# A change to a kernel

A Trainium2 kernel in raw Bass. Each change is traced through the code before it is run; then its result is given, and at the end why.

## The inputs

From the reference program:

~~~python
kernel_name = 'mk_lm_tower_d1_tok_ids768_r4_644d17'
~~~

The reference program's inputs, by name, type and shape:

~~~text
x: int32 [32, 256]
L0_tok_embedding: float32 [8000, 192]
L0_tok_pos_enc: float32 [256, 192]
L0_tok_ln_g: float32 [4, 192]
L0_tok_ln_b: float32 [4, 192]
L0_tok_Win: float32 [4, 384, 192]
L0_tok_b_in: float32 [4, 384]
L0_tok_convw: float32 [4, 192, 4]
L0_tok_convb: float32 [4, 192]
L0_tok_Wd: float32 [4, 192, 192]
L0_tok_bd: float32 [4, 192]
L0_tok_WB: float32 [4, 192, 192]
L0_tok_bB: float32 [4, 192]
L0_tok_WC: float32 [4, 192, 192]
L0_tok_bC: float32 [4, 192]
L0_tok_Wout: float32 [4, 192, 192]
L0_tok_bout: float32 [4, 192]
L0_attn_wq: float32 [192, 192]
L0_attn_bq: float32 [192]
L0_attn_wk: float32 [192, 192]
L0_attn_bk: float32 [192]
L0_attn_wv: float32 [192, 192]
L0_attn_bv: float32 [192]
L0_attn_wo: float32 [192, 192]
L0_attn_bo: float32 [192]
L0_ffn_weight_t: int8 [192, 192]
L0_ffn_bias: float32 [192]
~~~

## The kernel

This version passes the check below. Parts that the changes do not touch are left out, as marked.

~~~python
from contextlib import ExitStack
import numpy as np
import concourse.bass as bass
from concourse import mybir
F32 = mybir.dt.float32
I32 = mybir.dt.int32
U32 = mybir.dt.uint32
BF16 = mybir.dt.bfloat16
ALU = mybir.AluOpType
ACT = mybir.ActivationFunctionType
AX = mybir.AxisListType.X
P = 128
D = 192
HI, LO = 128, 64
S = 256
# ... lines 16 to 19 left out
Z_H, Z_LC, B_PAD, B_H, C_H, Z_COLS = 0, 128, 256, 448, 576, 704
B_LOW = (B_PAD + 64, B_PAD)
# ... lines 22 to 30 left out
def wait(eng, sem, value):
    if isinstance(value, int) and value <= 0:
        return
    eng.wait_ge(sem, value)
def build(nc, tokens, embedding, pos_enc, w_uv_d, w_z_d, w_o_d, gain_d, vec_d, bout, w_qkv_d, b_qkv_d, w_out_d,
          b_out_d, w_ffn_d, b_ffn_d, rope_d, out):
    L = w_uv_d.shape[1]
# ... lines 38 to 42 left out
    with ExitStack() as ctx:
# ... lines 44 to 47 left out
        def sem(name):
            return ctx.enter_context(nc.semaphore(name))
# ... lines 50 to 82 left out
        sums = sa("sums", [P, 2, UV_COLS])
# ... lines 84 to 88 left out
        w_z = sa("w_z", [P, 2, 2, Z_COLS], F32R)
        w_z_rest = sa("w_z_rest", [P, 2, 2, Z_COLS], F32R)
        ucr_h = sa("ucr_h", [P, 2, 2 * S], F32R)
        ucr_l = sa("ucr_l", [P, 2, 2 * S], F32R)
        ucr_r = sa("ucr_r", [P, 2, 2 * S], F32R)
# ... lines 94 to 110 left out
        cb_l = sa("cb_l", [P, 2, S])
        hc_h = sa("hc_h", [P, 2 * S])
        hc_l = sa("hc_l", [P, S])
        ysb = sa("ysb", [P, 2, CT])
        layers_memory.close()
        rows_memory.close()
        xs1 = sb("xs1", [P, 2, 2, 2 * D], F32R)
        h1_t = sb("h1_t", [P, 2, 3, P], F32R)
        st2 = sb("st2", [P, 4, 6])
        mv2 = sb("mv2", [P, 4, 2])
        lnt2 = sb("lnt2", [P, 3, 4])
        rstd2 = sb("rstd2", [P, 4])
        mx = sb("mx", [P, 2, 2, H])
        o_sum = sb("o_sum", [P, 2, H])
        qk_rows = sb("qk_rows", [P, 2, 2, 2 * D])
        parts = sb("parts", [P, 2, 2, 2, H, HS], F32R)
        v_rows = sb("v_rows", [P, 2, 2, D])
        v_aug = sb("v_aug", [P, 2, 2, H, 2 * DH])
        rot = sb("rot", [P, 2, 2 * H, 2, R])
        mx_t = sb("mx_t", [H, 2, S], F32R)
        q_t = sb("q_t", [P, 2, H // 2, S], F32R)
        k_t = sb("k_t", [P, 2, H // 2, S], F32R)
        probs = sb("probs", [P, 2, 2, 4 * S])
        o_t = sb("o_t", [P, 3 * S])
        o_rows = sb("o_rows", [P, 2, D])
        or_t = sb("or_t", [P, 2 * S])
        xn2 = sb("xn2", [P, 2, D])
        xq = sb("xq", [P, 2, D], BF16)
        xq_t = sb("xq_t", [P, 2 * S], BF16)
        y_out = sb("y_out", [P, 2, 2, D])
        banks = [ps(f"banks{i}") for i in range(4)]
        (B_UH, B_ZH, B_BH, B_BL, B_VH, B_UVL, B_ZCL, B_CH) = [banks[i // 2][:, i % 2, :] for i in range(8)]
        B_T = (B_BH, B_BL, B_CH)
        B_O = (B_UH, B_ZH)
        s_w = sem("s_w")
        s_tok = sem("s_tok")
        s_ident = sem("s_ident")
        s_identr = sem("s_identr")
        s_ones = sem("s_ones")
        s_pad = sem("s_pad")
        s_zero = sem("s_zero")
        s_nbd = sem("s_nbd")
        s_tokstep = sem("s_tokstep")
        s_tokT = sem("s_tokT")
        s_idx = sem("s_idx")
        s_idx4 = sem("s_idx4")
        s_emb = [sem(f"s_emb{k}") for k in range(FIRST)]
        s_pos = sem("s_pos")
        s_wo = sem("s_wo")
        s_layer = [sem(f"s_layer{l}") for l in range(L)]
        gain_spread = sem("gain_spread")
        sums_step = sem("sums_step")
        sums_ready = sem("sums_ready")
        means_done = sem("means_done")
        w_centred = sem("w_centred")
        w_biased = sem("w_biased")
        w_rounded = sem("w_rounded")
        w_split = sem("w_split")
        mean_spread = sem("mean_spread")
        qkv_means = sem("qkv_means")
        qkv_centred = sem("qkv_centred")
        qkv_rounded = sem("qkv_rounded")
        qkv_split = sem("qkv_split")
        x_loaded = sem("x_loaded")
        stats_done = sem("stats_done")
        var_ready = sem("var_ready")
        ln_step = sem("ln_step")
        rstd_ready = sem("rstd_ready")
        xs_rounded = sem("xs_rounded")
        xs_ready = sem("xs_ready")
        t_done = sem("t_done")
        ht_ready = sem("ht_ready")
        uh_done = sem("uh_done")
        ul_done = sem("ul_done")
        uv_done = sem("uv_done")
        u_saved = sem("u_saved")
        tap_first_h = sem("tap_first_h")
        tap_first_l = sem("tap_first_l")
        taps = sem("taps")
        uc_rounded = sem("uc_rounded")
# ... lines 191 to 196 stand in the diff
        decay_ready = sem("decay_ready")
        b_done = sem("b_done")
        c_done = sem("c_done")
        inp_step = sem("inp_step")
        scan_step = sem("scan_step")
        hc_step = sem("hc_step")
        o_done = sem("o_done")
        y_copied = sem("y_copied")
        x_biased = sem("x_biased")
        x_updated = sem("x_updated")
        s_out = [sem(f"s_out{k}") for k in range(2)]
        s_w2 = sem("s_w2")
        s_const = sem("s_const")
        s_identb = sem("s_identb")
        mt_placed = [sem(f"mt_placed{k}") for k in range(2)]
        names = """stats2_done var2_ready ln2_step rstd2_ready xs1_rounded xn1_ready t1_done h1_ready qk_done qk_saved roped hi_ready parts_ready v_done v_saved
            v_placed tr_done tr_saved s_done max_done mt_done mt_saved st_done exp_done av_done
            ot_saved or_done o_step o_ready ott_done ott_saved wo_done x1_biased x1_ready xn2_ready
            q_step xq_ready xt_done xt_saved ff_done x2_biased y_ready""".split()
        (stats2_done, var2_ready, ln2_step, rstd2_ready, xs1_rounded, xn1_ready, t1_done, h1_ready, qk_done, qk_saved, roped, hi_ready, parts_ready, v_done, v_saved,
         v_placed, tr_done, tr_saved, s_done, max_done, mt_done, mt_saved, st_done, exp_done, av_done,
         ot_saved, or_done, o_step, o_ready, ott_done, ott_saved, wo_done, x1_biased, x1_ready, xn2_ready,
         q_step, xq_ready, xt_done, xt_saved, ff_done, x2_biased, y_ready) = [sem(name) for name in names]
        def half(b):
            return slice(b * LO, (b + 1) * LO)
        def tile_of(c, k):
            return bass.ds((c * CT + k) * D, D)
        def steps(eng, step):
            LEAD = 6
            for l in range(L):
                for k in range(LEAD):
                    m = l * NCH + k
                    step(lambda lag, m=m: item(m - lag), l, k)
                last = NCH - (4 if l == 0 else 2)
                with eng.Fori(0, (last - LEAD) // 2) as j:
                    for s in range(2):
                        base = LEAD + s
                        step(lambda lag, l=l, base=base, j=j: (
                            l * NCH + base - lag + 2 * j, l, base - lag + 2 * j, (base - lag) % 2), l, None)
                for m in range(l * NCH + last, (l + 1) * NCH):
                    step(lambda lag, m=m: item(m - lag), l, m - l * NCH)
            for m in range(ITEMS, ITEMS + 3):
                step(lambda lag, m=m: item(m - lag), L, m - ITEMS)
        def item(n):
            return (n, n // NCH, n % NCH, n % 2) if 0 <= n < ITEMS else None
        def first_of_layer(it):
            return isinstance(it[0], int) and it[2] == 0
        def ahead(n, k):
            return min(n + k, ITEMS) if isinstance(n, int) else n + k
        PREP_SUMS, PREP_MEANS, PREP_CENTRE, PREP_ROUND, PREP_SPLIT = 2, 3, 4, 5, 5
        PREP_LATER = 10
        QKV_MEANS, QKV_CENTRE, QKV_ROUND, QKV_SPLIT = (3, 4), (4, 5), 14, 15
        QKV_COLS = ((0, 2 * D), (2 * D, 3 * D))
        def prepared(l, k, place):
            return l + 1 if k == place + (PREP_LATER if l == 0 else 0) and l + 1 < L else None
        SEQ = NT // 2
        LEAD2 = 10
        EARLY = 2
        def steps2(eng, step):
            for m in range(EARLY, LEAD2):
                step(lambda lag, m=m: m if lag is None else seq(m - lag))
            with eng.Fori(0, (SEQ - LEAD2) // 2) as j:
                for s in range(2):
                    step(lambda lag, s=s, j=j: LEAD2 + s + 2 * j if lag is None else (
                        LEAD2 + s - lag + 2 * j, (LEAD2 + s - lag) % 2))
            for m in range(SEQ, SEQ + 7):
                step(lambda lag, m=m: m if lag is None else seq(m - lag))
        def seq(n):
            return (n, n % 2) if 0 <= n < SEQ else None
        def rows_of(n, k):
            return bass.ds((2 * n + k) * D, D)
        B_W, B_S, B_ST, B_OT, B_OT2 = (B_VH, B_UVL), (B_BH, B_BL), (B_UH, B_ZH), B_ZCL, B_CH
        B_SS, B_SST = banks[1][:], banks[0][:]
        B_H1, B_H2, B_MT, B_QK, B_OR, B_V, B_OTT, B_FF, B_WO = (
            B_W[1], B_W[0], B_W[0], (B_W[0], B_W[1]), (B_W[1], B_W[0]), B_W[0], B_W[1], B_W[1], B_W[1])
        B_HEADS = [B_W[k] for k in (0, 1, 0, 1, 0, 0)]
        B_XT = B_OT2[:, S:2 * S]
        block = ctx.enter_context(nc.Block())
        @block.sync
        def _(sp):
# ... lines 277 to 291 left out
            for k, (lo, hi) in enumerate(((0, P), (P, D))):
# ... lines 293 to 322 left out
        def _(pool):
# ... lines 324 to 343 left out
            for n in range(FIRST):
                wait(pool, s_idx4, n + 1)
                gather(n, n, n % 2)
                if n == 1:
                    for k, value in enumerate((EPS, -0.5, 1.5)):
# ... lines 349 to 358 left out
            def split_weights(l):
# ... lines 360 to 364 left out
                for k in range(2):
                    nc.gpsimd.tensor_tensor(w_z_rest[:, s, k, :], raw_z[:, k, :], w_z[:, s, k, :].bitcast(F32),
# ... lines 367 to 496 left out
                    add_rows(0, b_out, x1_biased)
                    inverse_deviation2(1)
                    rounded_there(1, seq(1))
                    round_rows2(seq(1))
                    attention_constants()
                elif l == L and k == 2:
                    for t in range(2):
                        rotate(seq(0), t)
                    for t in range(2):
                        pool.wait_ge(hi_ready, t + 1)
                        low_parts(0, t)
                    pool.wait_ge(xn1_ready, 2)
                    add_rows(1, b_out, x1_biased)
            steps(pool, step)
            def step2(at):
                inverse_deviation2(at(None))
                rounded_there(at(None), at(0))
                if at(1) is not None:
                    rotate(at(1), 0)
                round_rows2(at(0))
                it = at(3)
                if it is not None:
                    n, s = it
                    wait(pool, v_saved, n + 1)
                    wait(pool, av_done, 3 * (n - 1))
                    nc.gpsimd.tensor_tensor(
                        v_aug[:, s, :, :, 0:DH], v_rows[:, s].rearrange("p k (h d) -> p k h d", d=DH),
                        b_qkv[:, 2 * D:3 * D].rearrange("p (h d) -> p h d", d=DH)[:, None].broadcast_to([P, 2, H, DH]),
                        ALU.add).then_inc(v_placed, 1)
                it = at(1)
                if it is not None:
                    n, s = it
                    rotate(it, 1)
                    for t in range(2):
                        wait(pool, hi_ready, 2 * n + t + 1)
                        if t == 1 and at(0) is not None:
                            wait(pool, xn1_ready, at(0)[0] + 1)
                        low_parts(s, t)
                it = at(0)
                if it is not None:
                    n, s = it
                    if at(1) is None:
                        wait(pool, xn1_ready, n + 1)
                    add_rows(n, b_out, x1_biased)
                it = at(6)
                if it is not None:
                    n, s = it
                    wait(pool, xn2_ready, n + 1)
                    add_rows(n, b_ffn, x2_biased)
            steps2(pool, step2)
        @block.tensor
        def _(pe):
            pe.wait_ge(s_ident, 2)
            pe.wait_ge(s_tokstep, 4)
            nc.tensor.transpose(B_ZH[:, 0:NT], tok_n[:], ident[0:NT, 0:NT]).then_inc(s_tokT, 1)
            pe.wait_ge(s_ones, 1)
            pe.wait_ge(s_identr, 1)
            def means(l):
                pe.wait_ge(s_layer[l], W_LAYER)
                pe.wait_ge(gain_spread, 2)
                nc.tensor.matmul(B_VH[:, 0:UV_COLS], gain_rows[:, 0, :], raw_uv[:, 0, :], start=True, stop=False)
                nc.tensor.matmul(B_VH[:, 0:UV_COLS], gain_rows[0:LO, 1, :], raw_uv[0:LO, 1, :], start=False, stop=True)
                for g in range(3):
                    c = slice(g * P, (g + 1) * P)
                    o = B_VH[:, UV_COLS + g:UV_COLS + g + 1]
                    nc.tensor.matmul(o, raw_uv[:, 0, c], gain[:, l, 0, 1:2], start=True, stop=False)
                    last = nc.tensor.matmul(o, raw_uv[0:LO, 1, c], gain[0:LO, l, 1, 1:2], start=False, stop=True)
                last.then_inc(means_done, 1)
            def means_of_sums(l):
                pe.wait_ge(mean_spread, 1)
                pe.wait_ge(sums_ready, 2 * l)
                nc.tensor.matmul(B_ZCL[:, 0:UV_COLS], gain_rows[:, 0, :], sums[:, 0, :], start=True, stop=True)
                for g in range(3):
                    last = nc.tensor.matmul(B_ZCL[:, UV_COLS + g:UV_COLS + g + 1], sums[:, 1, g * P:(g + 1) * P],
                                            ones[:, 0:1], start=True, stop=True)
                last.then_inc(means_done, 1)
            def uv_product(l, col, out):
                c, s = slice(col, col + HI), l % 2
                passes = ((w_uv[:, s, 0, c], ht[0]), (w_uv[:, s, 1, c], ht[1]), (w_uv[:, s, 2, c], ht[2]),
                          (w_uv_rest[:, s, 0, c], ht[0]), (w_uv_rest[:, s, 1, c], ht[1]))
# ... lines 577 to 598 stand in the diff
                n, l, c, s = it
                if first_of_layer(it):
                    pe.wait_ge(w_split, 4 * (l + 1))
                wait(pe, ht_ready, n + 1)
                wait(pe, sv_l_ready, n)
                uv_product(l, UV_L, B_UVL).then_inc(ul_done, 1)
                wait(pe, sv_ready, n)
                uv_product(l, UV_V, B_VH).then_inc(uv_done, 1)
                wait(pe, x_updated, n - 2)
                uv_product(l, UV_H, B_UH).then_inc(uh_done, 1)
            def z_c(it, centred):
                if it is None:
                    return
# ... lines 612 to 623 stand in the diff
                n, l, c, s = it
                wait(pe, xs_ready, n + 1)
                wait(pe, inp_step, 2 * (n - 2))
                for g in range(3):
                    if g == 2:
                        wait(pe, hc_step, 2 * (n - 2) - 1)
                    for k in range(CT):
                        last = nc.tensor.transpose(B_T[g][:, k * P:(k + 1) * P].bitcast(F32R),
                                                   xs[:, k, g * P:(g + 1) * P], identr[:])
                last.then_inc(t_done, 1)
            def rows(it):
                if it is None:
                    return
                n, l, c, s = it
                if first_of_layer(it) and l == 0:
                    pe.wait_ge(s_wo, 16 * (1 + L))
                wait(pe, sv_ready, n + 1)
                wait(pe, x_updated, n)
                wait(pe, tap_first_h, ahead(n, 3))
                def out(k, y):
                    return B_O[k // 2][:, 2 * D + k % 2:2 * D + k % 2 + 1] if y else (
                        B_O[k // 2][:, (k % 2) * D:(k % 2 + 1) * D])
                def high(k):
                    return slice(k * P, (k + 1) * P)
                def low(k):
                    return slice((k % 2) * P, (k % 2 + 1) * P)
                for k in range(CT):
                    if k == 2:
                        wait(pe, dh_ready, ahead(n, 2))
                    nc.tensor.matmul(out(k, False), sv_h[:, s, high(k)], w_o[:, l, 0, :], start=(k % 2 == 0), stop=False,
                                     skip_group_check=True)
                wait(pe, hc_step, 2 * (n + 1))
                for k in range(CT):
                    nc.tensor.matmul(out(k, True), hc_h[:, high(k)], ones[:, 0:1], start=False, stop=False,
                                     skip_group_check=True)
                for k in (0, 2, 1, 3):
                    nc.tensor.matmul(out(k, False), sv_l[half(k // 2), s, low(k)], w_o[half(k // 2), l, 1, :],
                                     start=False, stop=True, skip_group_check=True)
                for k in (0, 2, 1, 3):
                    last = nc.tensor.matmul(out(k, True), hc_l[half(k // 2), low(k)], ones[half(k // 2), 0:1],
                                            start=False, stop=True, skip_group_check=True)
                last.then_inc(o_done, 1)
            def b_c(it):
                if it is None:
# ... lines 668 to 676 stand in the diff
                pe.wait_ge(mean_spread, 1)
                nc.tensor.matmul(B_ZCL[:, 0:hi - lo], gain_rows[:, 0, :], raw_qkv[:, 0, lo:hi], start=True, stop=False)
                nc.tensor.matmul(B_ZCL[:, 0:hi - lo], gain_rows[0:LO, 1, :], raw_qkv[0:LO, 1, lo:hi], start=False,
                                 stop=True).then_inc(qkv_means, 1)
            means(0)
            def rows_turned(src, dst, idn):
                for k in range(2):
                    nc.tensor.transpose(dst[:, k * P:(k + 1) * P], src[:, k, 0:HI], idn)
                for k in range(2):
                    last = nc.tensor.transpose(dst[0:LO, S + k * P:S + (k + 1) * P], src[:, k, HI:D], idn)
                return last
            def both_rows_times(turned, w, cols, dst):
                for k in range(2):
                    nc.tensor.matmul(dst[:, k * D:(k + 1) * D], turned[:, k * P:(k + 1) * P], w[:, 0, cols],
                                     start=(k == 0), stop=False, skip_group_check=True)
                for k in range(2):
                    last = nc.tensor.matmul(dst[:, k * D:(k + 1) * D], turned[0:LO, S + k * P:S + (k + 1) * P],
                                            w[0:LO, 1, cols], start=False, stop=True, skip_group_check=True)
                return last
            def turn_heads(it, g):
                if it is None:
                    return
                n, s = it
                wait(pe, parts_ready, 2 * (n + 1))
                for o in range(2):
                    for t in range(2):
                        last = nc.tensor.transpose(B_HEADS[g][:, (2 * o + t) * P:(2 * o + t + 1) * P].bitcast(F32R),
                                                   parts[:, s, t, o, 2 * g:2 * g + 2, :].rearrange("p h d -> p (h d)"),
                                                   identr[:])
                last.then_inc(tr_done, 1)
            def scores(it, g):
                if it is None:
                    return
                n, s = it
                wait(pe, tr_saved, 6 * n + g + 1)
                wait(pe, max_done, 6 * n + g)
                for t in range(2):
                    for j in range(2):
                        q = slice(HS * j, HS * j + HS)
                        last = nc.tensor.matmul(B_S[j][:, t * S:(t + 1) * S], q_t[q, s, g, t * P:(t + 1) * P],
                                                k_t[q, s, g, :], start=True, stop=True)
                last.then_inc(s_done, 1)
            def scores_t(it, g):
                if it is None:
                    return
                n, s = it
                wait(pe, mt_placed[s], 16 * (n - s) + 32)
                wait(pe, exp_done, 6 * n + g)
                for t in range(2):
                    for j in range(2):
                        q = slice(HS * j, HS * j + HS)
                        last = nc.tensor.matmul(B_ST[j][:, t * S:(t + 1) * S], k_t[q, s, g, t * P:(t + 1) * P],
                                                q_t[q, s, g, :], start=True, stop=True)
                last.then_inc(st_done, 1)
            def values(it, p):
                if it is None:
                    return
                n, s = it
                wait(pe, exp_done, 6 * n + 2 * p + 2)
                wait(pe, v_placed, n + 1)
                if p == 0:
                    wait(pe, ot_saved, n)
                bank, c = ((B_OT, 0), (B_OT, S), (B_OT2, 0))[p]
                for t in range(2):
                    for h in range(4):
                        last = nc.tensor.matmul(bank[32 * h:32 * h + 32, c:c + S], v_aug[:, s, t, 4 * p + h, :],
                                                probs[:, (s + p) % 2, h // 2,
                                                      (2 * (h % 2) + t) * S:(2 * (h % 2) + t + 1) * S],
                                                start=(t == 0), stop=(t == 1), skip_group_check=True)
                last.then_inc(av_done, 1)
            def turn_max(it):
                if it is None:
                    return
                n, s = it
                wait(pe, max_done, 6 * (n + 1))
                for t in range(2):
                    last = nc.tensor.transpose(B_MT[0:H, t * P:(t + 1) * P], mx[:, s, t, :], ident[:])
                last.then_inc(mt_done, 1)
            X1_PARTS = [(t_, g_) for t_ in range(2) for g_ in range(3)]
            def turn_x1(it, second):
# ... lines 757 to 760 left out
                for k, (t_, g_) in enumerate(X1_PARTS[4:] if second else X1_PARTS[:4]):
# ... lines 762 to 764 left out
            def qkv_product(t_, cols, dst):
                passes = ((0, w_qkv[:, 0, cols]), (1, w_qkv[:, 1, cols]), (2, w_qkv[:, 2, cols]),
                          (0, w_qkv_rest[:, 0, cols]), (1, w_qkv_rest[:, 1, cols]))
                for k, (g_, w) in enumerate(passes):
                    last = nc.tensor.matmul(dst, h1_t[:, t_, g_, :], w, start=(k == 0), stop=(k == len(passes) - 1))
                return last
            def project_qk(it, t):
# ... lines 772 to 775 left out
                qkv_product(t, slice(0, 2 * D), B_QK[t][:, 0:2 * D]).then_inc(qk_done, 1)
            def project_v(it):
# ... lines 778 to 780 left out
                for t in range(2):
                    last = qkv_product(t, slice(2 * D, 3 * D), B_V[:, t * D:(t + 1) * D])
# ... lines 783 to 798 left out
            def project_o(it):
# ... lines 800 to 803 left out
                both_rows_times(or_t, w_out, slice(0, D), B_WO).then_inc(wo_done, 1)
# ... lines 805 to 810 left out
            def feed_forward(it):
# ... lines 812 to 815 left out
                both_rows_times(xq_t, w_ffn, slice(0, D), B_FF).then_inc(ff_done, 1)
# ... lines 817 to 820 left out
            def step(at, l, k):
                first = l == L and k == 2
# ... lines 823 to 827 left out
                if first:
# ... lines 829 to 833 left out
                if first:
                    project_qk(seq(0), 0)
                b_c(at(3))
                if first:
# ... lines 838 to 912 left out
        def _(act):
# ... lines 914 to 918 left out
            def round_weights(l):
                s = l % 2
                wait(act, c_done, (l - 1) * NCH)
                act.wait_ge(s_layer[l], W_LAYER)
                for k in range(2):
                    act.activation(w_z[:, s, k, :], raw_z[:, k, :], ACT.Identity).then_inc(w_rounded, 1)
# ... lines 925 to 929 left out
            def save_u(it, part):
# ... lines 931 to 933 left out
                if part:
                    wait(act, ul_done, n + 1)
                    wait(act, taps, 6 * n)
                    for b in range(2):
                        last = act.activation(u_l[half(b), 3:3 + S], B_UVL[0:LO, b * S:(b + 1) * S], ACT.Identity,
# ... lines 939 to 945 left out
            def first_tap(it, part):
# ... lines 947 to 949 left out
                if part:
                    wait(act, uc_ready, n - 1)
                    wait(act, inp_step, 2 * (n - 1))
                    for b in range(2):
                        last = act.activation(uc_l[half(b), s], B_UVL[0:LO, b * S:(b + 1) * S], ACT.Identity,
# ... lines 955 to 959 left out
            def decay(it):
# ... lines 961 to 963 left out
                wait(act, zh_done, n + 1)
                wait(act, scan_step, 2 * (n - 1))
                act.activation(dc_h[:, s], B_ZH[:].rearrange("p (b t) -> p b t", b=2), ACT.Sigmoid, scale=-1.0,
                               bias=v(l, 0, V_BD)).then_inc(dh_ready, 1)
                wait(act, z_done, n + 1)
                for b in range(2):
                    act.activation(dc_l[half(b), s], B_ZCL[0:LO, b * S:(b + 1) * S], ACT.Sigmoid, scale=-1.0,
                                   bias=v(l, 1, V_BD)[0:LO])
                wait(act, hc_step, 2 * (n - 1))
                for b in range(2):
                    last = act.activation(cb_l[half(b), s], B_ZCL[LO:P, b * S:(b + 1) * S], ACT.Identity,
# ... lines 975 to 994 left out
            def round_uc(it):
# ... lines 996 to 999 left out
                wait(act, c_done, n - 1)
                for b in range(2):
                    last = act.activation(ucr_l[half(b), s, b * S:(b + 1) * S], uc_l[half(b), s], ACT.Identity)
                last.then_inc(uc_rounded, 1)
                wait(act, taps, 6 * n + 6)
                act.activation(ucr_h[:, s, :], uc_h[:, s].rearrange("p b t -> p (b t)"), ACT.Identity
                               ).then_inc(uc_rounded, 1)
            def gates(it):
# ... lines 1008 to 1012 left out
                for b in range(2):
                    last = act.activation(sv_l[half(b), s, :], B_UVL[LO:P, b * S:(b + 1) * S], ACT.Sigmoid,
# ... lines 1015 to 1018 left out
            def turned(src, dst, t_sem, n, done):
                wait(act, t_sem, n + 1)
                act.activation(dst[:, 0:S], src[:, 0:S], ACT.Identity)
                act.activation(dst[0:LO, S:2 * S], src[0:LO, S:2 * S], ACT.Identity).then_inc(done, 1)
# ... lines 1023 to 1125 left out
        def _(dve):
# ... lines 1127 to 1138 left out
            nc.vector.tensor_copy(idx[:, 0:NT], B_ZH[:, 0:NT]).then_inc(s_idx, 1)
# ... lines 1140 to 1147 left out
            def centre_weights(l):
                dve.wait_ge(means_done, l + 1)
                bank = B_VH if l == 0 else B_ZCL
                for k in range(3):
                    nc.vector.scalar_tensor_tensor(out=raw_uv[:, k, :], in0=raw_uv[:, k, :], scalar=gain[:, l, k, 0:1],
                                                   in1=bank[:, 0:UV_COLS], op0=ALU.mult,
                                                   op1=ALU.subtract).then_inc(w_centred, 1)
                whole, low, high = slice(0, P), slice(0, LO), slice(LO, P)
                for part, which, rows, g in ((0, V_BU, whole, 0), (1, V_BU, low, 1), (1, V_BV, high, 1),
                                             (0, V_BV, whole, 2)):
                    b = v(l, part, which)[rows]
                    last = nc.vector.tensor_tensor(b, b, bank[rows, UV_COLS + g:UV_COLS + g + 1], ALU.add)
# ... lines 1160 to 1166 left out
            def split_weights():
# ... lines 1168 to 1171 left out
                for k in range(2):
                    nc.vector.tensor_tensor(w_z_rest[:, 0, k, :], raw_z[:, k, :], w_z[:, 0, k, :].bitcast(F32),
                                            ALU.subtract).then_inc(w_split, 1)
            def centre_qkv(part):
                lo, hi = QKV_COLS[part]
                dve.wait_ge(qkv_means, part + 1)
                for p in range(3):
                    nc.vector.tensor_tensor(raw_qkv[:, p, lo:hi], raw_qkv[:, p, lo:hi], B_ZCL[:, 0:hi - lo],
# ... lines 1180 to 1244 left out
            def rest_of_uc(it, part):
# ... lines 1246 to 1249 left out
                if part == 0:
                    nc.vector.tensor_tensor(ucr_r[:, s, :], uc_h[:, s].rearrange("p b t -> p (b t)"),
                                            ucr_h[:, s, :].bitcast(F32), ALU.subtract).then_inc(uc_ready, 1)
                else:
                    for b in range(2):
                        q = slice(b * S, (b + 1) * S)
                        nc.vector.tensor_tensor(ucr_l[half(1 - b), s, q], uc_l[half(b), s],
                                                ucr_l[half(b), s, q].bitcast(F32), ALU.subtract)
# ... lines 1258 to 1260 left out
            def recurrence_high(it):
# ... lines 1262 to 1264 left out
                wait(dve, b_done, n + 1)
                nc.vector.scalar_tensor_tensor(out=inp_h[:], in0=B_BH[:].rearrange("p (b t) -> p b t", b=2),
                                               scalar=v(l, 0, V_BB), in1=uc_h[:, s], op0=ALU.add,
                                               op1=ALU.mult).then_inc(inp_step, 1)
                nc.vector.scalar_tensor_tensor(out=inp_l[:], in0=B_BL[:, 0:S], scalar=v(l, 1, V_BB), in1=uc_l[:, s],
# ... lines 1270 to 1277 left out
            def recurrence_rest(it):
# ... lines 1279 to 1284 left out
                wait(dve, c_done, n + 1)
                wait(dve, o_done, n)
                wait(dve, scan_step, 2 * n + 1)
                nc.vector.scalar_tensor_tensor(out=hc_h[:], in0=B_CH[:], scalar=v(l, 0, V_BC),
# ... lines 1289 to 1321 left out
            def norm_statistics(first, second):
                for it, k0 in ((first, 0), (second, 2)):
# ... lines 1324 to 1327 left out
            def norm_variances(first, second):
                for it, k0 in ((first, 0), (second, 2)):
# ... lines 1330 to 1333 left out
            def norm_rows(m, it, k0, dst, done):
# ... lines 1335 to 1341 left out
                last.then_inc(done, 1)
# ... lines 1343 to 1468 left out
            def step2(at):
                m, first, second = at(None), at(0), at(6)
# ... lines 1471 to 1473 left out
                norm = first is not None or second is not None
# ... lines 1475 to 1480 left out
                if norm:
                    norm_statistics(first, second)
# ... lines 1483 to 1489 left out
                if norm:
                    norm_variances(first, second)
# ... lines 1492 to 1504 left out
                rest_of_rows2(m, first)
# ... lines 1506 to 1525 left out
def kernel(**inputs):
# ... lines 1527 to 1532 left out
    def columns(m, order):
        mats = [m[k][:, :HI] if high else m[k][:, HI:] for k, high in order]
# ... lines 1535 to 1538 left out
    uv = _np.stack([uv[:HI], _np.concatenate([uv[HI:], uv[:LO]], axis=0), uv[LO:]], axis=2)
    mats["0"] = _np.zeros_like(mats["B"])
    z = columns(mats, (("z", 1), ("z", 0), ("C", 0), ("0", 0), ("B", 0), ("0", 0), ("B", 1), ("C", 1)))
    z = _np.stack([z[:HI], _np.concatenate([z[HI:], z[HI:]], axis=0)], axis=2)
    wo = g["L0_tok_Wout"].transpose(2, 0, 1)
    wo = _np.stack([wo[:HI], _np.concatenate([wo[HI:], wo[HI:]], axis=0)], axis=2)
    ln = _np.stack([g["L0_tok_ln_g"], g["L0_tok_ln_b"]], axis=-1).transpose(1, 0, 2)
    ln = _np.stack([ln[:HI], _np.concatenate([ln[HI:], ln[:LO]], axis=0), ln[LO:]], axis=2)
    qkv = _np.concatenate([g["L0_attn_wq"], g["L0_attn_wk"], g["L0_attn_wv"]], axis=0).T
    qkv = _np.stack([qkv[:HI], _np.concatenate([qkv[HI:], qkv[:LO]], axis=0), qkv[LO:]], axis=1)
# ... lines 1549 to 1552 left out
    vec = _np.stack([vec[:HI], _np.concatenate([vec[HI:], vec[HI:]], axis=0)], axis=2)
# ... lines 1554 to 1569 left out
~~~

## The check

Each version is built for the chip and then run in the instruction-level simulator with its race detector on. The run must end, and the outputs must be finite and agree with the reference within bounds. A version can fail by a data race, a semaphore race, a deadlock, NaN or inf, wrong values, a read of memory that it has not written, or a refusal by the build. The simulator fills memory that was never written with NaN and refuses most reads of bytes that still belong to an earlier tile. The race detector takes semaphore waits and drains, with what follows from them, as order. Queue order serves between TensorE's matmuls and transposes, except in the row-tile case below; on another engine it does not order a compute instruction's write after an earlier compute instruction's read, whatever the distance. It also counts as data races, when nothing orders them, two engines on one PSUM bank and 32-partition quadrant, reads included; two matmuls from different row tiles of one tiling mode into one bank and quadrant; and two Pool instructions in which different Q7 cores both read or both write the same 16 partitions, the cores being counted from each operand's start partition. A wait on an engine's compute instruction covers its earlier compute instructions. Most reads of SBUF or PSUM bytes last written under another tensor's name are refused, padding included.

## Change 1, to the kernel above

~~~diff
--- before.py
+++ after.py
@@ -191,6 +191,8 @@
         uc_ready = sem("uc_ready")
         sv_l_ready = sem("sv_l_ready")
         sv_ready = sem("sv_ready")
+        z_low = sem("z_low")
+        bc_low = sem("bc_low")
         zh_done = sem("zh_done")
         z_done = sem("z_done")
         dh_ready = sem("dh_ready")
@@ -577,22 +579,21 @@
                 for k, (w, r) in enumerate(passes):
                     last = nc.tensor.matmul(out[:], w, r[:], start=(k == 0), stop=(k == len(passes) - 1))
                 return last
-            def z_product(l, col, b, out):
-                c, s = slice(col, col + HI), l % 2
-                passes = ((w_z[:, s, 0, c], ucr_h), (w_z[:, s, 1, c], ucr_l), (w_z[:, s, 0, c], ucr_r),
-                          (w_z_rest[:, s, 0, c], ucr_h), (w_z_rest[:, s, 1, c], ucr_l))
+            def full_passes(l, col, s, q, out, first, last):
+                c, w_s = slice(col, col + HI), l % 2
+                passes = ((w_z[:, w_s, 0, c], ucr_h), (w_z[:, w_s, 1, c], ucr_l), (w_z[:, w_s, 0, c], ucr_r),
+                          (w_z_rest[:, w_s, 0, c], ucr_h))
                 for k, (w, r) in enumerate(passes):
-                    last = nc.tensor.matmul(out[:], w, r[:, b, :], start=(k == 0), stop=(k == len(passes) - 1))
-                return last
-            def b_low_product(l, s, out):
-                for b in range(2):
-                    c, w_s, q = slice(B_LOW[b], B_LOW[b] + HI), l % 2, slice(b * S, (b + 1) * S)
-                    passes = ((w_z[:, w_s, 0, c], ucr_h), (w_z[:, w_s, 1, c], ucr_l), (w_z[:, w_s, 0, c], ucr_r),
-                              (w_z_rest[:, w_s, 0, c], ucr_h), (w_z_rest[:, w_s, 1, c], ucr_l))
-                    for k, (w, r) in enumerate(passes):
-                        last = nc.tensor.matmul(out[:, 0:S], w, r[:, s, q], start=(b == 0 and k == 0),
-                                                stop=(b == 1 and k == len(passes) - 1))
-                return last
+                    done = nc.tensor.matmul(out, w, r[:, s, q], start=first and k == 0,
+                                            stop=last and k == len(passes) - 1, skip_group_check=True)
+                return done
+            def low_pass(l, col, s, b, out, first, last):
+                c, w_s = slice(col, col + HI), l % 2
+                return nc.tensor.matmul(out, w_z_rest[half(b), w_s, 1, c], ucr_l[half(b), s, b * S:(b + 1) * S],
+                                        start=first, stop=last, skip_group_check=True)
+            BOTH = slice(0, 2 * S)
+            def seq_of(bank, b):
+                return bank[:, b * S:(b + 1) * S]
             def uv(it):
                 if it is None:
                     return
@@ -612,12 +613,17 @@
                 n, l, c, s = it
                 wait(pe, uc_ready, n + 1)
                 wait(pe, x_updated, n - 1)
-                z_product(l, Z_H, s, B_ZH).then_inc(zh_done, 1)
                 wait(pe, decay_ready, n)
                 if centred is not None:
                     pe.wait_ge(w_centred, 3 * (centred + 1))
                     pe.wait_ge(w_biased, 2 * centred + 1)
-                z_product(l, Z_LC, s, B_ZCL).then_inc(z_done, 1)
+                low_pass(l, Z_H, s, 0, seq_of(B_ZH, 0), True, False).then_inc(z_low, 1)
+                low_pass(l, Z_LC, s, 1, seq_of(B_ZCL, 1), True, False).then_inc(z_low, 1)
+                full_passes(l, Z_H, s, BOTH, B_ZH[:], False, False)
+                wait(pe, z_low, 2 * (n + 1))
+                low_pass(l, Z_H, s, 1, seq_of(B_ZH, 1), False, True).then_inc(zh_done, 1)
+                low_pass(l, Z_LC, s, 0, seq_of(B_ZCL, 0), False, False)
+                full_passes(l, Z_LC, s, BOTH, B_ZCL[:], False, True).then_inc(z_done, 1)
             def transposes(it):
                 if it is None:
                     return
@@ -668,9 +674,18 @@
                     return
                 n, l, c, s = it
                 wait(pe, ht_ready, ahead(n, 3))
-                z_product(l, B_H, s, B_BH)
-                b_low_product(l, s, B_BL).then_inc(b_done, 1)
-                z_product(l, C_H, s, B_CH).then_inc(c_done, 1)
+                low_pass(l, B_H, s, 0, seq_of(B_BH, 0), True, False).then_inc(bc_low, 1)
+                low_pass(l, C_H, s, 1, seq_of(B_CH, 1), True, False).then_inc(bc_low, 1)
+                full_passes(l, B_H, s, BOTH, B_BH[:], False, False)
+                wait(pe, bc_low, 3 * n + 2)
+                low_pass(l, B_LOW[0], s, 0, B_BL[:, 0:S], True, False).then_inc(bc_low, 1)
+                low_pass(l, B_H, s, 1, seq_of(B_BH, 1), False, True)
+                for b in range(2):
+                    full_passes(l, B_LOW[b], s, slice(b * S, (b + 1) * S), B_BL[:, 0:S], False, False)
+                wait(pe, bc_low, 3 * (n + 1))
+                low_pass(l, C_H, s, 0, seq_of(B_CH, 0), False, False)
+                low_pass(l, B_LOW[1], s, 1, B_BL[:, 0:S], False, True).then_inc(b_done, 1)
+                full_passes(l, C_H, s, BOTH, B_CH[:], False, True).then_inc(c_done, 1)
             def qkv_mean(part):
                 lo, hi = QKV_COLS[part]
                 pe.wait_ge(s_w2, W2_ALL)
~~~

### Trace

1. The hunks, in order.
- Hunk 1 adds semaphores `z_low` and `bc_low`.
- Hunk 2 replaces `z_product` and `b_low_product` by `full_passes` (four K=128 passes) and `low_pass` (one K=64 matmul: `w_z_rest[half(b), w_s, 1, c]` against `ucr_l[half(b), s, b*S:(b+1)*S]`), plus `BOTH` and `seq_of`.
- Hunk 3 (`z_c`) moves the `B_ZH` work below the `decay_ready` and `w_centred` waits and interleaves `B_ZH` (bank 1) with `B_ZCL` (bank 6).
- Hunk 4 (`b_c`) interleaves `B_BH` (bank 2), `B_CH` (bank 7) and `B_BL` (bank 3), with two `bc_low` waits.

2. Arithmetic. `round_uc` writes `ucr_l[half(b), s, b*S:(b+1)*S]` with the rounded `uc_l`; `rest_of_uc` writes `ucr_l[half(1 - b), s, q]` with the remainder. The host stacks `z[HI:]` twice, so both halves of `w_z[:, s, 1]` hold the same rows. The old fifth pass gave, per sequence b, rest-weight times rounded value plus rest-weight times remainder. The new `low_pass` keeps the first product and drops the second, a product of two rounding remainders. The analogous product `w_z_rest` times `ucr_r` was never formed for the high part. The dropped term is second order in the rounding error, far below the terms kept.

3. Operands. For b=0 both operands start at partition 0, for b=1 both at 64, with 64 rows, 128 columns, N=256, output on 128 partitions. The Trainium skill, "TensorE: Matmul & The Clock Gate", has the row tile follow the operands' start partition at 0/32/64/96, so these are row tiles 0 and 64 of one mode. Full passes over `BOTH` have N=512 fp32, one bank; `BOTH` equals the old `r[:, b, :]`. The bytes read are a subset of what the old fifth pass read under the same names, behind `uc_ready >= n+1` in `z_c`. Two more semaphores: the printed ones come to roughly 110 plus `FIRST` and `L`, against the 256 on the core, of which some are reserved.

4. Written-bits, `B_ZH`. The Trainium skill, "PSUM — Partial Sum Buffer", states that a start matmul clears the bits of the whole bank on the quadrants it writes, and a later matmul overwrites where a bit is clear and adds where it is set. Low b=0 starts on columns 0:256, all four quadrants. The first full pass adds on 0:256 and overwrites 256:512; three more add; low b=1 adds on 256:512. No other start hits bank 1 in between, so both halves hold five terms.

5. Written-bits, the others. `B_ZCL`: start on 256:512; low b=0 finds 0:256 clear and overwrites; four full passes add everywhere. `B_CH` has the same order as `B_ZCL`, `B_BH` the same as `B_ZH`. `B_BL[:, 0:S]`: start with `B_LOW[0]`, b=0; eight full passes; then low with `B_LOW[1]`, b=1. Each `B_LOW[b]` stays paired with sequence b as in `b_low_product`. Each of the five banks gets exactly one start per item.

6. Row tiles in `z_c`. Can tile 0 and tile 64 meet in one bank? Bank 1 gets tile 0 first and tile 64 later; bank 6 gets tile 64 first and tile 0 later. Between stands `wait(pe, z_low, 2 * (n + 1))`. Item 0 waits for 2, item 1 for 4, a middle item 7 for 16, the last for `2*ITEMS`: always the count of all increments issued so far, both of this item included. The two first low passes run on different banks, as do the two second ones. The pairs are ordered by that wait.

7. Is `z_low` racy? Two row tiles increment it, and only even values are waited on. The next increments are issued after the wait on the same engine, so value `2(n+1)` can only be met by all of them. `steps` hands each n to `z_c` once and in rising order, with n a register expression inside `Fori`, as in the existing `hc_step, 2 * (n + 1)` wait.

8. Row tiles in `b_c`. Three increments per item. Item 0: A (bank 2, tile 0) and B (bank 7, tile 64) bring `bc_low` to 2; wait `3*0+2 = 2`; C (bank 3, tile 0) brings 3; D (bank 2, tile 64) follows A through the wait; wait 3; E (bank 7, tile 0) follows B; F (bank 3, tile 64) follows C. Item 1 waits 5 and 6, item 7 waits 23 and 24, the last `3*ITEMS-1` and `3*ITEMS`. At each wait no later increment has been issued. All three same-bank pairs are closed.

9. Across items and functions. D is tile 64 on bank 2; the next item's A is tile 0 on bank 2. A waits on `ht_ready >= ahead(n, 3)`; the transposes behind it wait `inp_step >= 2*(n-2)`, and `inp_step` follows `wait(dve, b_done, n + 1)`. F, issued after D, increments `b_done`, and a wait covers earlier instructions. At the tail `ahead` clamps to `ITEMS`: with N=`ITEMS`, transposes of item N-1 wait `inp_step >= 2(N-3)`, which covers b_c items up to N-4 only. Items N-2 and N-1 therefore need another line.

10. The tail. b_c(N-1) must follow `recurrence_high(N-2)`, which reads banks 2 and 3; the passing code needed that same order for its start matmuls. `rows(n)` waits `hc_step >= 2*(n+1)`, and `hc_h` is produced after `wait(dve, c_done, n + 1)`, so `rows(N-2)` issued before `b_c(N-1)` supplies it. The order within `step` (lines 823 to 838) is partly left out. The first write to each bank still comes after the same `ht_ready` wait, and any wait that orders it after the VectorE read also orders it after D, E and F through `b_done` and `c_done`. `B_CH` is now first written earlier, second in `b_c` rather than last, with no wait crossed by that move.

11. `rows` writes bank 1 with tile 64 (k=2,3) and the next `z_c` starts there with tile 0. `z_c` waits `x_updated >= n-1`, which stands before both old and new first writes; its producer lines are left out. In the other direction `rows` waits `dh_ready`, which follows `zh_done`, incremented by the last bank 1 write. Bank 6: `qkv_mean` uses a tile-0 K=64 matmul. The wait between `qkv_mean` and the last `z_c` is not printed; four full passes end each item as before.

12. Consumers. `zh_done` sits on the last bank 1 write, `z_done` on the last bank 6 write, `c_done` on the last bank 7 write; `b_done` on F covers banks 2 and 3. While ScalarE reads bank 1, TensorE writes bank 6; while VectorE reads banks 2 and 3, TensorE writes bank 7.

13. Deadlock. `B_ZH(n)` now also follows `decay_ready >= n` and `w_centred`. `decay(n-1)` needs `z_done >= n`, already issued. `centre_weights` needs `means_done`, issued earlier on TensorE, since the old wait would otherwise have hung. Could VectorE need `zh_done(n)` before `centre_weights`? Its printed consumers of item n (`recurrence_high`) need `b_done(n)`, issued after `z_c(n)`; the VectorE step order is left out.

14. Weighing. No printed line gives a certain fault. The riskiest new accesses are D, E and F, opposite row tiles into banks already written, closed by `wait(pe, bc_low, 3 * n + 2)` and `wait(pe, bc_low, 3 * (n + 1))`. Residual risk: an unordered tile pair across functions in unprinted lines, then the delayed `zh_done`. The version should pass.

Verdict before the run: it passes the check (chance of passing: 80 in 100).

### Result

The version passed the check. It also gave the right result on a Trainium2 chip.

## Why change 1 passed

A near version failed with a data race:

~~~text
PsumBankConflict: PSUM bank conflict (core 0): PE WRITE(banks0) and the earlier PE WRITE(banks0) both use PSUM bank 1, partitions 0-31, and nothing orders them: the earlier instruction is PE instruction #64 and engine PE is only synchronized with PE instructions through #48. PSUM collision: two Tensor Engine matmuls from different row tiles (stationary operands at SBUF partitions 0 and 64, tiling mode 64x128) write the same PSUM bank quadrant (partitions 0-127 and 0-127) without ordering. The PE array runs different row tiles of one tiling mode concurrently; on trn2 this is NRT error 1004 (PSUM_COLLISION) at 4 or more fp32 columns per matmul and silently wrong sums at 1-2 columns.
[cut]
~~~

From that version to this one:

~~~diff
--- before.py
+++ after.py
@@ -192,4 +192,6 @@
         sv_l_ready = sem("sv_l_ready")
         sv_ready = sem("sv_ready")
+        z_low = sem("z_low")
+        bc_low = sem("bc_low")
         zh_done = sem("zh_done")
         z_done = sem("z_done")
@@ -616,7 +618,8 @@
                     pe.wait_ge(w_centred, 3 * (centred + 1))
                     pe.wait_ge(w_biased, 2 * centred + 1)
-                low_pass(l, Z_H, s, 0, seq_of(B_ZH, 0), True, False)
-                low_pass(l, Z_LC, s, 1, seq_of(B_ZCL, 1), True, False)
+                low_pass(l, Z_H, s, 0, seq_of(B_ZH, 0), True, False).then_inc(z_low, 1)
+                low_pass(l, Z_LC, s, 1, seq_of(B_ZCL, 1), True, False).then_inc(z_low, 1)
                 full_passes(l, Z_H, s, BOTH, B_ZH[:], False, False)
+                wait(pe, z_low, 2 * (n + 1))
                 low_pass(l, Z_H, s, 1, seq_of(B_ZH, 1), False, True).then_inc(zh_done, 1)
                 low_pass(l, Z_LC, s, 0, seq_of(B_ZCL, 0), False, False)
@@ -672,11 +675,13 @@
                 n, l, c, s = it
                 wait(pe, ht_ready, ahead(n, 3))
-                low_pass(l, B_H, s, 0, seq_of(B_BH, 0), True, False)
-                low_pass(l, C_H, s, 1, seq_of(B_CH, 1), True, False)
+                low_pass(l, B_H, s, 0, seq_of(B_BH, 0), True, False).then_inc(bc_low, 1)
+                low_pass(l, C_H, s, 1, seq_of(B_CH, 1), True, False).then_inc(bc_low, 1)
                 full_passes(l, B_H, s, BOTH, B_BH[:], False, False)
-                low_pass(l, B_LOW[0], s, 0, B_BL[:, 0:S], True, False)
+                wait(pe, bc_low, 3 * n + 2)
+                low_pass(l, B_LOW[0], s, 0, B_BL[:, 0:S], True, False).then_inc(bc_low, 1)
                 low_pass(l, B_H, s, 1, seq_of(B_BH, 1), False, True)
                 for b in range(2):
                     full_passes(l, B_LOW[b], s, slice(b * S, (b + 1) * S), B_BL[:, 0:S], False, False)
+                wait(pe, bc_low, 3 * (n + 1))
                 low_pass(l, C_H, s, 0, seq_of(B_CH, 0), False, False)
                 low_pass(l, B_LOW[1], s, 1, B_BL[:, 0:S], False, True).then_inc(b_done, 1)
~~~

`low_pass` contracts 64 rows from `half(b)`, so b=0 is row tile 0 and b=1 is row tile 64, and each of the five banks now gets both. The deciding rule is in the message and in the Trainium skill, "PSUM — Partial Sum Buffer": different row tiles may not write one bank at the same time, and software must order them.

The message names bank 1, `B_ZH`, with stationary operands at partitions 0 and 64. The pair is `low_pass(l, Z_H, s, 0, ...)` (#64) and `low_pass(l, Z_H, s, 1, ...)`: apart from the transpose of `tok_n`, which comes before #48, no other printed 64-row matmul writes bank 1 that early. In the near version only the `B_ZCL` low pass and the four matmuls of `full_passes` stood between them, with no wait, and PE was synchronized only through #48.

The passing version adds `.then_inc(z_low, 1)` twice and `wait(pe, z_low, 2 * (n + 1))`: 2, 4, 6 and so on, every increment issued so far. That wait also orders the `B_ZCL` pair. In `b_c`, `3 * n + 2` orders the `B_BH` and `B_CH` pairs, and `3 * (n + 1)` the `B_BL` pair; a failure without these two is not run.

The same skill page says matmuls start and complete in program order, while the message counts the pair as unordered. Whether the near version collides on a chip, with four full passes between, is not run.

The trace in hindsight. The forecast was right. Steps 6 and 8 decided it; 2, 4, 16 and 5/6, 23/24 recount correctly.

Step 5, "exactly one start per item", is false for bank 1: `rows` also starts there at k=2, outside the `z_c` group. It is also false for bank 6 in the items where `means_of_sums` or `qkv_mean` start there, and for banks 2, 3 and 7, where `transposes` starts too.

Step 11, "four full passes end each item as before", is false: `z_product` had five. Full passes also order nothing for the race detector, as the near run shows.

Steps 9 (producer of `ht_ready`), 10 (`rows` before `b_c` at the tail), 11 (`x_updated`, `qkv_mean`) and 13 (step orders) rested on left-out lines. The pass settles those doubts for the check: no unordered tile pair, no deadlock from the delayed `zh_done`, and the dropped product within bounds.

To carry over. When a K=128 matmul is split into K=64 matmuls from partitions 0 and 64, list the row tiles that write each PSUM bank and find a wait or an explicit drain between every opposite pair, a wait with a count that covers the earlier matmul of the pair. K=128 matmuls issued in between do not count as that order in the check.
